# A change to a kernel

A Trainium2 kernel in raw Bass. Each change is traced through the code before it is run; then its result is given, and at the end why.

## The reference

~~~python
import numpy as np
import jax
import jax.numpy as jnp
def _softmax(x, axis=-1):
    return jax.nn.softmax(x, axis=axis)
def _gelu(x):
    return jax.nn.gelu(x, approximate=True)
def _silu(x):
    return jax.nn.silu(x)
def _sigmoid(x):
    return jax.nn.sigmoid(x)
def _layernorm(x, axis=-1, eps=1e-05):
    m = jnp.mean(x, axis=axis, keepdims=True)
    v = jnp.var(x, axis=axis, keepdims=True)
    return (x - m) / jnp.sqrt(v + eps)
def _scatter_add(tgt, idx, src, axis=0):
    return tgt.at[idx].add(src)
def _segment_sum(src, seg, n):
    return jax.ops.segment_sum(src, seg, n)
kernel_name = 'mk_adj_preln_d1_adj_r2_953be4'
def setup_inputs(seed: int=0):
    np.random.seed(seed)
    _w = jnp.asarray
    def _rec_inputs():
        import jax
        import jax.numpy as jnp
        _gk = jax.random.key(seed)
        x = -0.0005207 + 1.001 * jax.random.normal(jax.random.fold_in(_gk, 1), (8192, 128), jnp.float32)
        _a = jax.random.bernoulli(jax.random.fold_in(_gk, 2), 0.00195312, (8192, 8192))
        adj = _a.astype(jnp.int32)
        return (x, adj)
    x, adj = _rec_inputs()
    def _L0_gnn_setup():
        import jax, jax.numpy as jnp
        import numpy as np
        ALPHA = 0.2
        key = jax.random.key(seed)
        k1, k2, k3, k4 = jax.random.split(key, 4)
        N, Fin, Fout = (4096, 128, 128)
        h = jax.random.normal(k1, (N, Fin), dtype=jnp.float32)
        adj = jax.random.randint(k2, (N, N), 0, 2, dtype=jnp.int32)
        wlim = np.sqrt(6.0 / (Fin + Fout)).astype(np.float32)
        W = jax.random.uniform(k3, (Fin, Fout), dtype=jnp.float32, minval=-wlim, maxval=wlim)
        alim = np.sqrt(6.0 / (2 * Fout + 1)).astype(np.float32)
        a = jax.random.uniform(k4, (2 * Fout, 1), dtype=jnp.float32, minval=-alim, maxval=alim)
        return {'h': h, 'adj': adj, 'W': W, 'a': a}
    _L0_gnn_all = _L0_gnn_setup()
    _L0_gnn_in = {k: v for k, v in _L0_gnn_all.items() if k in ('W', 'a')}
    del _L0_gnn_all
    return {'x': x, 'adj': adj, 'L0_gnn_W': _L0_gnn_in['W'], 'L0_gnn_a': _L0_gnn_in['a']}
def reference(x, adj, L0_gnn_W, L0_gnn_a):
    import jax
    import jax.numpy as jnp
    def _L0_gnn_ref(h, adj, W, a):
        import jax, jax.numpy as jnp
        import numpy as np
        ALPHA = 0.2
        Fout = W.shape[1]
        Wh = h @ W
        a1, a2 = (a[:Fout, 0], a[Fout:, 0])
        f1 = Wh @ a1
        f2 = Wh @ a2
        e = jax.nn.leaky_relu(f1[:, None] + f2[None, :], negative_slope=ALPHA)
        e = jnp.where(adj == 0, -jnp.inf, e)
        attention = jax.nn.softmax(e, axis=1)
        h_prime = attention @ Wh
        return h_prime
    h = jnp.maximum(_layernorm(x, axis=-1), 0.0)
    x = x + _L0_gnn_ref(h, adj, L0_gnn_W, L0_gnn_a)
    return x
_drawn_inputs = setup_inputs
def setup_inputs(seed=0):
    import zlib
    import numpy as np
    out = dict(_drawn_inputs(seed))
    spreads = {}
    factors = {}
    for name, (base, spread) in spreads.items():
        noise = np.random.default_rng([zlib.crc32(name.encode()), seed]).standard_normal(out[name].shape)
        drawn = base * np.exp(spread * noise) if base else spread * noise
        out[name] = jnp.asarray(drawn.astype(out[name].dtype))
    for name, factor in factors.items():
        out[name] = (out[name] * factor).astype(out[name].dtype)
    return out
~~~

## The kernel

This version passes the check below. Parts that the changes do not touch are left out, as marked.

~~~python
import math
from contextlib import ExitStack
import concourse.bass as bass
from concourse import mybir
ALU = mybir.AluOpType
ACT = mybir.ActivationFunctionType
AX_X = mybir.AxisListType.X
F32 = mybir.dt.float32
F16 = mybir.dt.float16
BF16 = mybir.dt.bfloat16
U8 = mybir.dt.uint8
U16 = mybir.dt.uint16
I32 = mybir.dt.int32
P = 128
PACK = 4
BANK = 512
CHUNK = PACK * BANK
SLOPE = 0.2
EPS = 1e-5
LOW = 2048.0
NEG = 3.0e38
F2_LIMIT = 6.0
WH_LIMITS = (2.0 ** -8, 2.0 ** 6)
SCALE = 256.0
CAP = 32000.0
CUT = 1.0 - 2.0 ** -11
TOP = 512.0
NORM = 1.01
SECOND = 200.0
SPLIT = 256.0 / SECOND
ABOVE = 0.1
def gat_kernel(nc, x, adj, W, a, out):
    N, D = x.shape
    Fo = W.shape[1]
    NB = N // P
    NQ = NB // PACK
    NC = N // CHUNK
    KC = CHUNK // BANK
    UN = NC * KC
    GC = PACK * NC
    NW = 8
    MR = 4
    AHEAD = 6
    EARLY = 10
    HALF = PACK // 2
    E1 = Fo + 1
    WC = Fo + 2
    LOADS = [(0, 1), (1, 2), (2, 4), (4, 6), (6, 10), (10, 16)]
    BATCHES = [(0, 2), (2, 4), (4, 6), (6, 8), (8, 12), (12, 16)]
    CENTRED = 2
    STATS = {0: (6, 7), 1: (8,), 2: (9, 10), 3: (11,), 4: (12,), 5: (13,), 6: (14,), 7: (15,)}
    ROOTS = {0: 2, 1: 3, 4: 4, 8: 5}
    SECONDS = {0: (2,), 13: (16,), 14: (17, 18), 15: (19, 20, 21)}
    MIXES = {13: (15, 16), 14: (17, 18), 15: (19,)}
    PARTS = {0: (12,), 1: (13,), 2: (14, 15)}
    FIRSTS = {3: 4, 6: 5, 10: 6, 14: 7}
    HALVES = {4: 4, 7: 5, 11: 6, 15: 7}
    assert D == P and Fo == P and N % CHUNK == 0 and GC == NQ and UN == NQ and BATCHES[-1][1] == NQ
    def batch_of(g):
        return next(k for k, (lo, hi) in enumerate(BATCHES) if lo <= g < hi)
    with ExitStack() as ctx:
        def sb(name, shape, dt):
            return ctx.enter_context(nc.sbuf_tensor(name, shape, dt))
        def ps(name, shape, dt):
            return ctx.enter_context(nc.psum_tensor(name, shape, dt))
        def sem(name):
            return ctx.enter_context(nc.semaphore(name))
        xm = sb("xm", [P, NQ, BANK], F32)
        masks = sb("masks", [P, GC, CHUNK], U8)
        wh = sb("wh", [P, NB, WC], F32)
# ... lines 71 to 77 left out
        ident = sb("ident", [P, P], F32)
        wx = sb("wx", [P, WC], F32)
        wt = sb("wt", [P, P], F32)
        a_sb = sb("a_sb", [P, 2], F32)
        a_row = sb("a_row", [2, P], F32)
        cst = sb("cst", [P, 3], F32)
        stats = sb("stats", [P, NB, 3], F32)
# ... lines 85 to 87 left out
        lim = sb("lim", [P, 3], F32)
# ... lines 89 to 94 left out
        acc = ps("acc", [P, 4, BANK], F32)
        stage = ps("stage", [P, 4, BANK], F32)
        s = {n: sem(n) for n in (
# ... lines 98 to 103 left out
            "wtp_ready", "wt_ready", "wap_ready", "wx_ready", "norms_ready",
            "exps_ready", "packed_ready", "e_ready", "rowp_ready", "e_kept", "row_ready",
            "scaled_ready", "high_ready", "pair_ready",
            "second_ready", "mixed", "marked", "lows_scaled", "sums_ready", "inv_ready", "fin_scaled", "limits_ready", "limits_turned", "flag_ready",
            "transposed", "weighted", "used", "acc_done", "acc_free",
            "g_fin", "g_step", "g_shift", "g_probs", "g_tp", "g_t", "g_sums")}
        adj_loaded = [s[f"adj_loaded{c}"] for c in range(NC)]
        adj_second = [s[f"adj_second{c}"] for c in range(NC)]
        first_loaded = [s[f"first_loaded{k}"] for k in range(UN)]
# ... lines 113 to 116 left out
        adj_half = adj.rearrange("(q p s) (c k) -> q c p s k", p=P, s=PACK, k=CHUNK)
        adj_first = adj.rearrange("(q p s) (b k) -> q b p s k", p=P, s=PACK, k=BANK)
        words = masks.bitcast(F32)
        edges4 = masks.bitcast(I32)[:].rearrange("p (c h a) k -> p c h a k", h=2, a=2)
        twos = masks.bitcast(U16)[:].rearrange("p (c h a) k -> p c h a k", h=2, a=2)
        pairv = pairs[:].rearrange("p t (h c) -> p t h c", h=2)
        wtq = wt_ring[:].rearrange("p w (h k) -> p w h k", h=2)
        wtv = wt_ring.bitcast(F16)[:].rearrange("p w (r i h) -> p w r h i", r=PACK, h=2)
        exps = stage[:, 3, 256 - 2 * PACK:256].rearrange("p (r e) -> p r e", e=2)
        packedv = packed.bitcast(F16)[:].rearrange("p t (e h) -> p t e h", h=2)
        split = marks.bitcast(U16)
# ... lines 128 to 136 left out
            def load_x(k):
                lo, hi = LOADS[k]
                sp.dma_start(xm[:, lo:hi, :], x_dram[:, lo:hi, :]).then_inc(x_loaded[k], 16)
# ... lines 140 to 164 left out
        def _(pool):
            def load(q, c, r):
                nc.gpsimd.dma_start(masks[:, c * PACK + r, :], adj_dram[q, r, c]).then_inc(
                    adj_loaded[c] if r < 2 else adj_second[c], 16)
            def load_part(u):
                c, k = u // KC, u % KC
                nc.gpsimd.dma_start(masks[:, c * PACK:(c + 1) * PACK, k * BANK:(k + 1) * BANK],
                                    adj_first[0, u]).then_inc(first_loaded[u], 16)
# ... lines 173 to 178 left out
            for u in range(2, EARLY):
                load_part(u)
            def mix(u):
                c, k = u // KC % NC, u % KC
                if u < UN:
                    pool.wait_ge(first_loaded[u], 16)
                elif k == 0:
                    pool.wait_ge(adj_loaded[c], u // UN * 16)
                pool.wait_ge(s["second_ready"], u + 1)
                sl = slice(k * P, (k + 1) * P)
                nc.gpsimd.tensor_tensor(edges4[:, c, 0, :, sl], edges4[:, c, 0, :, sl], edges4[:, c, 1, :, sl],
                                        ALU.add).then_inc(s["mixed"], 1)
            def normalise(g):
                pool.wait_ge(s["ln_ready"], batch_of(g))
                pool.wait_ge(s["xt_ready"], g - 1)
                for r in range(1, PACK):
                    t = g * PACK + r
                    ins = nc.gpsimd.tensor_scalar(xn[:, g % 2, r * P:(r + 1) * P], xm[:, g, r * P:(r + 1) * P],
                                                  small[:, 5, t:t + 1], small[:, 6, t:t + 1], ALU.mult, ALU.add)
                ins.then_inc(s["xn_pool"], 1)
            def load_half(q, c, h):
                at = c * PACK + HALF * h
                nc.gpsimd.dma_start(masks[:, at:at + HALF, :], adj_half[q, c, :, HALF * h:HALF * (h + 1), :]
                                    ).then_inc(adj_second[c] if h else adj_loaded[c], 16)
            def load_second(n):
                pool.wait_ge(s["mixed"], (n - NC + 1) * KC)
                load_half(n // NC, n % NC, 1)
            def load_first(n):
                pool.wait_ge(s["transposed"], (n - NC + 1) * KC)
                load_half(n // NC, n % NC, 0)
            def scaled(g):
                pool.wait_ge(s["exps_ready"], g + 1)
                nc.gpsimd.tensor_tensor(tmp[:, g % 2, :, 0:Fo], wh[:, g * PACK:(g + 1) * PACK, 0:Fo],
                                        tmp[:, g % 2, :, Fo:E1].to_broadcast([P, PACK, Fo]), ALU.mult
                                        ).then_inc(s["scaled_ready"], 1)
            def sums(q):
                pool.wait_ge(s["acc_free"], (q + 1) * PACK)
                nc.gpsimd.tensor_scalar(fin[:, :, E1:2 * E1], fin[:, :, E1:2 * E1], 1.0 / LOW, None, ALU.mult
                                        ).then_inc(s["lows_scaled"], 1)
                pool.wait_ge(s["lows_scaled"], q + 1)
                nc.gpsimd.tensor_tensor(fin[:, :, 0:E1], fin[:, :, 0:E1], fin[:, :, E1:2 * E1], ALU.add
                                        ).then_inc(s["sums_ready"], 1)
            def outputs(q):
                pool.wait_ge(s["fin_scaled"], q + 1)
                y = xm[:, q, :].rearrange("p (r k) -> p r k", r=PACK)
                nc.gpsimd.tensor_tensor(y, fin[:, :, 0:Fo], y, ALU.add).then_inc(s["rows_done"], PACK)
# ... lines 225 to 230 left out
            load_part(EARLY)
            load_part(EARLY + 1)
            for b in range(UN):
                for u in MIXES.get(b, (b + 2,)):
                    mix(u)
                if b + 4 < NQ:
                    normalise(b + 4)
                if b + 2 < NQ:
# ... lines 239 to 242 left out
                    load_first(FIRSTS[b])
                if b in HALVES:
                    load_second(HALVES[b])
            load_second(2 * NC)
            for n in range(NC - 1, NQ * NC - 2):
                if NC <= n < NQ * NC - NC:
                    load_first(n + NC)
                for k in range(KC):
                    mix((n + 2) * KC + k)
                if n + 2 + NC < NQ * NC:
                    load_second(n + 2 + NC)
                if n >= NC and n % NC == 0:
                    sums(n // NC - 1)
                if n >= NC and n % NC == 2:
                    outputs(n // NC - 1)
            outputs(NQ - 2)
            pool.wait_ge(s["flag_ready"], 1)
            fast = pool.value_load(flag[0:1, 0:1], min_val=0, max_val=1)
            with pool.If(fast):
# ... lines 262 to 272 left out
        def _(pe):
            def x_transposes(g):
                if g < CENTRED:
                    pe.wait_ge(s["xn_dve"], g + 1)
                else:
                    pe.wait_ge(s["xn_ready"], g - CENTRED + 1)
                    pe.wait_ge(s["xn_pool"], g - CENTRED + 1)
                if g:
                    pe.wait_ge(s["ht_ready"], g)
                for r in range(PACK):
                    mm = nc.tensor.transpose(stage[:, 2, r * P:(r + 1) * P], xn[:, g % 2, r * P:(r + 1) * P], ident[:])
                mm.then_inc(s["xt_ready"], 1)
# ... lines 285 to 301 left out
            def spread(bank, first=False):
                for r in range(PACK):
                    column = packed[:, r, 0:1] if first else e_next[:, r:r + 1]
                    mm = nc.tensor.transpose(stage[:, bank, r * P:(r + 1) * P], column.to_broadcast([P, P]), ident[:])
                mm.then_inc(s["rowp_ready"], 1)
            def transposes(b, u):
                c, kk = b // KC, b % KC
                pe.wait_ge(s["mixed"], u + 1)
                for r in range(2):
                    mm = nc.tensor.transpose(stage[:, 0, r * P:(r + 1) * P], words[:, c * PACK + r, kk * P:(kk + 1) * P],
                                             ident[:])
                mm.then_inc(s["transposed"], 1)
            def product(b, r, k):
                w, t = (b * PACK + k) % NW, b * PACK + k
                st, end = b == 0 and k == 0, b == UN - 1 and k == PACK - 1
                def high():
                    return nc.tensor.matmul(acc[:, r, 0:2 * E1], wtv[:, w, r, 1, :], pairv[:, t, :, 0:E1],
                                            start=st, stop=end)
                def lower():
                    return nc.tensor.matmul(acc[:, r, 0:E1], wtv[:, w, r, 0, :], pairv[:, t, 0, 0:E1],
                                            start=False, stop=False)
                if end:
                    lower()
                    mm = high()
                else:
                    high()
                    mm = lower()
                if end and r < PACK - 1:
                    mm.then_inc(s["acc_done"], 1)
                if k == PACK - 1 and r == PACK - 1:
                    mm.then_inc(s["used"], 1)
            def unit(u, b, q):
                pe.wait_ge(s["weighted"], u * PACK + PACK)
                for r in range(PACK):
                    if b == 0:
                        pe.wait_ge(s["acc_free"], q * PACK - PACK + r + 1)
                    for k in range(PACK):
                        product(b, r, k)
            pe.wait_ge(s["ident_ready"], 1)
            pe.wait_ge(s["a_loaded"], 16)
            nc.tensor.matmul(acc[:, 2, 0:2], a_row[:], ident[0:2, 0:2], start=True, stop=True).then_inc(s["at_ready"], 1)
            pe.wait_ge(s["w_loaded"], 16)
            nc.tensor.transpose(stage[:, 0, 0:P], wx[:, 0:Fo], ident[:]).then_inc(s["wtp_ready"], 1)
            pe.wait_ge(s["wt_ready"], 1)
            pe.wait_ge(s["a_kept"], 1)
# ... lines 347 to 358 left out
            for b in range(UN):
                pe.wait_ge(s["pair_ready"], b + 1)
                if b == UN - 1:
                    pe.wait_ge(s["weighted"], UN * PACK)
                    for r in range(PACK):
                        for k in range(PACK):
                            product(b, r, k)
                        if r == 2:
                            pe.wait_ge(s["marked"], b + 2)
                            transposes((b + 2) % UN, b + 2)
                    continue
                for k in range(PACK):
                    pe.wait_ge(s["weighted"], b * PACK + k + 1)
                    for r in range(PACK):
                        if b == 0 and k == 0 and r == 1:
# ... lines 374 to 387 left out
                        spread(3)
                    if k == 2:
                        pe.wait_ge(s["marked"], b + 2)
                        transposes((b + 2) % UN, b + 2)
            with pe.Fori(1, NQ - 1) as q:
                for b in range(UN):
                    pe.wait_ge(s["marked"], q * UN + b + 2)
                    transposes((b + 2) % UN, q * UN + b + 2)
                    unit(q * UN + b, b, q)
                    if b == 2:
                        pe.wait_ge(s["e_kept"], q)
                        pe.wait_ge(s["e_ready"], q + 1)
                        spread(3)
            for b in range(UN):
                if b + 2 < UN:
                    pe.wait_ge(s["marked"], (NQ - 1) * UN + b + 2)
                    transposes(b + 2, (NQ - 1) * UN + b + 2)
                unit((NQ - 1) * UN + b, b, NQ - 1)
                if b == 4:
                    pe.wait_ge(s["limits_ready"], 1)
                    pe.wait_ge(s["e_kept"], NQ - 1)
                    for k in range(3):
# ... lines 410 to 445 left out
        def _(act):
            def normalise(g):
                act.wait_ge(s["ln_ready"], batch_of(g))
                act.wait_ge(s["xt_ready"], g - 1)
                t = g * PACK
                nc.scalar.activation(xn[:, g % 2, 0:P], xm[:, g, 0:P], ACT.Identity, scale=small[:, 5, t:t + 1],
                                     bias=small[:, 6, t:t + 1]).then_inc(s["xn_ready"], 1)
            def relu(g):
                act.wait_ge(s["xt_ready"], g + 1)
                if g >= 2:
                    act.wait_ge(s["whp_ready"], 2 * (g - 1))
                nc.scalar.activation(ht[:, g % 2, :], stage[:, 2, :], ACT.Relu).then_inc(s["ht_ready"], 1)
            def keep(g, h):
                act.wait_ge(s["whp_ready"], 2 * g + h + 1)
                t = g * PACK + 2 * h
                nc.scalar.activation(wh[:, t:t + 2, :],
                                     stage[:, 3, :].rearrange("p (r c) -> p r c", r=2)[:, :, 0:WC], ACT.Copy
                                     ).then_inc(s["wh_ready"], 1)
            def keep_scaled(h):
                act.wait_ge(s["whp_ready"], 2 + h + 1)
                fresh = acc[:, 1, :] if h else stage[:, 3, :]
                for r in range(2):
                    t = PACK + 2 * h + r
                    mm = nc.scalar.activation(wh[:, t, :], fresh[:, r * 256:r * 256 + WC], ACT.Identity,
                                              scale=small[:, 5, t:t + 1])
                mm.then_inc(s["wh_ready"], 1)
            def exponentials(g):
                if g == 0:
                    act.wait_ge(s["cst_ready"], 3)
                if g == 0:
                    act.wait_ge(s["wh_first"], 2)
                else:
                    act.wait_ge(s["wh_ready"], 2 * g)
                if g >= 2:
                    act.wait_ge(s["pair_ready"], g - 1)
                sl = slice(g * PACK, (g + 1) * PACK)
                nc.scalar.activation(exps, wh[:, sl, Fo:WC], ACT.Exp, scale=1.0 - SLOPE, bias=cst[:, 0:1])
                nc.scalar.activation(tmp[:, g % 2, :, Fo:E1], wh[:, sl, E1:WC], ACT.Exp, scale=-1.0,
                                     bias=cst[:, 1:2]).then_inc(s["exps_ready"], 1)
            def unpack(u, b, first=False):
                act.wait_ge(s["transposed"], u + 1)
                if not first or b >= MR:
                    act.wait_ge(s["weighted"], (u + 1 - MR) * PACK)
                nc.scalar.activation(split[:, b % MR, :].rearrange("p (s w) -> p s w", s=PACK),
                                     stage[:, 0, 0:BANK // 2].bitcast(U8).rearrange("p (w s) -> p s w", s=PACK),
                                     ACT.Copy, scale=SPLIT, bias=ABOVE).then_inc(s["marked"], 1)
            def keep_e(q, bank):
                act.wait_ge(s["rowp_ready"], q + 1)
                act.wait_ge(s["weighted"], (q - 1) * UN * PACK)
                nc.scalar.activation(stage[:, bank, :], stage[:, 3, :], ACT.Copy).then_inc(s["e_kept"], 1)
            def second(q, b):
                c, k = b // KC, b % KC
                if isinstance(q, int) and q == 0:
                    act.wait_ge(first_loaded[b], 16)
                elif k == 0:
                    act.wait_ge(adj_second[c], q * 16)
                sl = slice(k * BANK // 2, (k + 1) * BANK // 2)
                nc.scalar.activation(twos[:, c, 1, :, sl], twos[:, c, 1, :, sl], ACT.Copy, scale=SECOND
                                     ).then_inc(s["second_ready"], 1)
            def steady(q, b, more=True):
                unpack(q * UN + b, b)
                if more:
                    second(q + (b + AHEAD) // UN, (b + AHEAD) % UN)
            def evacuate(q):
                act.wait_ge(s["rows_done"], q * PACK)
                for r in range(PACK):
                    if r < PACK - 1:
                        act.wait_ge(s["acc_done"], q * (PACK - 1) + r + 1)
                    else:
                        act.wait_ge(s["used"], (q + 1) * UN)
                    nc.scalar.activation(fin[:, r, :], acc[:, r, 0:2 * E1], ACT.Copy).then_inc(s["acc_free"], 1)
            def divided(q):
                act.wait_ge(s["inv_ready"], q + 1)
                for r in range(PACK):
                    mm = nc.scalar.activation(fin[:, r, 0:Fo], fin[:, r, 0:Fo], ACT.Identity, scale=inv[:, r:r + 1])
                mm.then_inc(s["fin_scaled"], 1)
            def high_part(g):
                act.wait_ge(s["scaled_ready"], g + 1)
                nc.scalar.activation(pairv[:, g * PACK:(g + 1) * PACK, 0, 0:E1], tmp[:, g % 2],
                                     ACT.Copy, scale=1.0 / LOW).then_inc(s["high_ready"], 1)
            def root(k):
                sl = slice(BATCHES[k][0] * PACK, BATCHES[k][1] * PACK)
                if k == 0:
                    act.wait_ge(s["cst_ready"], 3)
                if k == 0:
                    act.wait_ge(s["mean_ready"], CENTRED)
                else:
                    act.wait_ge(s["var_ready"], k)
                nc.scalar.activation(small[:, 4, sl], stats[:, sl, 2], ACT.Ln, scale=1.0 / D, bias=cst[:, 2:3]
                                     ).then_inc(s["log_ready"], 1)
                act.wait_ge(s["log_ready"], k + 1)
                nc.scalar.activation(small[:, 3, sl], small[:, 4, sl], ACT.Exp, scale=-0.5
                                     ).then_inc(s["root_ready"], 1)
# ... lines 539 to 546 left out
            nc.scalar.activation(squares, stage[:, 0, 0:P], ACT.Square,
                                 accum_out=lim[:, 2:3]).then_inc(s["norms_ready"], 1)
            relu(0)
            root(0)
            second(0, 0)
            exponentials(0)
            relu(1)
            root(1)
# ... lines 555 to 557 left out
            keep_scaled(0)
            keep_scaled(1)
            exponentials(1)
            second(0, 1)
            relu(2)
            unpack(1, 1, first=True)
            normalise(3)
            for b in range(UN):
# ... lines 566 to 568 left out
                    keep(b + 2, 0)
                if b in ROOTS and b > 0:
                    root(ROOTS[b])
                for u in SECONDS.get(b, (b + 3,)):
                    second(u // UN, u % UN)
                if b == 0:
                    root(ROOTS[b])
                if b + 3 < NQ:
# ... lines 577 to 580 left out
                if b + 2 < UN:
                    unpack(b + 2, b + 2, first=True)
                if b == 0:
                    second(0, 3)
                if b + 4 < NQ:
                    normalise(b + 4)
            act.wait_ge(s["rowp_ready"], 2)
            nc.scalar.activation(stage[:, 2, :], stage[:, 3, :], ACT.Copy).then_inc(s["e_kept"], 1)
            steady(1, 0)
            steady(1, 1)
            act.wait_ge(s["norms_ready"], 1)
            evacuate(0)
            def group(q, bank):
                for b in range(2, UN):
                    steady(q, b)
                    if b == 6:
                        keep_e(q + 1, bank)
                    if b == 8:
                        divided(q - 1)
                steady(q + 1, 0)
                steady(q + 1, 1)
                evacuate(q)
            with act.Fori(0, (NQ - 2) // 2) as p:
                group(p * 2 + 1, 1)
                group(p * 2 + 2, 2)
            for b in range(2, UN):
                steady(NQ - 1, b, more=b + AHEAD < UN)
                if b == 8:
                    divided(NQ - 2)
            act.wait_ge(s["rows_done"], (NQ - 1) * PACK)
            for r in range(PACK):
# ... lines 612 to 637 left out
        def _(dve):
            steps = [0]
            def then(ins):
                steps[0] += 1
                ins.then_inc(s["dve_step"], 1)
                dve.wait_ge(s["dve_step"], steps[0])
            def statistics(g):
                for k, (lo, hi) in enumerate(LOADS):
                    if lo == g:
                        dve.wait_ge(x_loaded[k], 16)
                for r in range(0, PACK, 2):
                    t = g * PACK + r
                    ins = nc.vector.bn_stats(stats[:, t:t + 2, :].rearrange("p r c -> p (r c)"),
                                             xm[:, g, r * P:(r + 2) * P].rearrange("p (r k) -> p k r", r=2))
                if g < CENTRED:
                    ins.then_inc(s["mean_ready"], 1)
                elif any(hi == g + 1 for lo, hi in BATCHES):
                    ins.then_inc(s["var_ready"], 1)
# ... lines 656 to 673 left out
            def centre(g):
                dve.wait_ge(s["mean_ready"], g + 1)
                for r in range(PACK):
                    t = g * PACK + r
                    ins = nc.vector.tensor_scalar(xn[:, g % 2, r * P:(r + 1) * P], xm[:, g, r * P:(r + 1) * P],
                                                  stats[:, t, 1:2], None, ALU.subtract)
                ins.then_inc(s["xn_dve"], 1)
            def keep_scaled(h):
                dve.wait_ge(s["whp_ready"], h + 1)
                fresh = acc[:, 0, :] if h else stage[:, 3, :]
                rstd = small[:, 5, 2 * h:2 * h + 2].rearrange("p (r o) -> p r o", o=1)
                nc.vector.tensor_tensor(wh[:, 2 * h:2 * h + 2, :],
                                        fresh.rearrange("p (r c) -> p r c", r=2)[:, :, 0:WC],
                                        rstd.to_broadcast([P, 2, WC]), ALU.mult).then_inc(s["wh_first"], 1)
            def pack(g):
                dve.wait_ge(s["exps_ready"], g + 1)
                sl = slice(g * PACK, (g + 1) * PACK)
                then(nc.vector.tensor_scalar(packedv[:, sl, :, 1], exps, CAP, CUT, ALU.min, ALU.mult))
                nc.vector.scalar_tensor_tensor(out=packedv[:, sl, :, 0], in0=exps, scalar=CAP,
                                               in1=packedv[:, sl, :, 1], op0=ALU.min, op1=ALU.subtract
                                               ).then_inc(s["packed_ready"], 1)
            def low_part(g):
                dve.wait_ge(s["high_ready"], g + 1)
                sl = slice(g * PACK, (g + 1) * PACK)
                nc.vector.scalar_tensor_tensor(out=pairv[:, sl, 1, 0:E1], in0=pairv[:, sl, 0, 0:E1],
                                               scalar=-LOW, in1=tmp[:, g % 2], op0=ALU.mult,
                                               op1=ALU.add).then_inc(s["pair_ready"], 1)
            def weights(bank, b, blocks=range(PACK)):
                edges = marks[:, b % MR, :].rearrange("p (s w h) -> p s h w", s=PACK, h=2)
                e_row = stage[:, bank, :].rearrange("p (h k) -> p h k", h=2)
                for k in blocks:
                    t = b * PACK + k
                    nc.vector.scalar_tensor_tensor(out=wtq[:, t % NW], in0=e_row,
                                                   scalar=packed[:, t, 1:2], in1=edges[:, k],
                                                   op0=ALU.max, op1=ALU.mult).then_inc(s["weighted"], 1)
            def first_weights(b):
                dve.wait_ge(s["packed_ready"], b + 1)
                if b == 0:
                    dve.wait_ge(s["rowp_ready"], 1)
                dve.wait_ge(s["marked"], b + 1)
                if b >= 2:
                    dve.wait_ge(s["used"], b - 1)
                weights(1, b, range(0, HALF))
                if b == 0:
                    low_part(b)
                elif b - 1 in ROOTS and b > 1:
                    inverses(ROOTS[b - 1])
                weights(1, b, range(HALF, PACK))
                if b > 0:
                    low_part(b)
            def next_group(q):
                dve.wait_ge(s["rowp_ready"], q)
                nc.vector.tensor_copy(e_next[:], packed[:, bass.ds(q * PACK, PACK), 0]).then_inc(s["e_ready"], 1)
            nc.vector.memset(cst[:, 0:1], float(math.log(SCALE))).then_inc(s["cst_ready"], 1)
            nc.vector.memset(cst[:, 1:2], float(math.log(TOP * LOW) - F2_LIMIT)).then_inc(s["cst_ready"], 1)
            nc.vector.memset(cst[:, 2:3], EPS).then_inc(s["cst_ready"], 1)
            statistics(0)
            centre(0)
# ... lines 732 to 757 left out
            def check():
                dve.wait_ge(s["limits_turned"], 1)
                square_limits = [v * v / (NORM * D) for v in WH_LIMITS]
                then(nc.vector.reduce_max(glim[0:1, :], stage[0:1, 3, 0:3 * P].rearrange("p (k i) -> p k i", k=3), AX_X))
                then(nc.vector.tensor_scalar(gs[0:1, 0:1], glim[0:1, 0:1], glim[0:1, 1:2], F2_LIMIT, ALU.max, ALU.is_le))
                then(nc.vector.tensor_scalar(gs[0:1, 1:2], glim[0:1, 2:3], square_limits[1], gs[0:1, 0:1],
                                             ALU.is_le, ALU.mult))
                nc.vector.tensor_scalar(flag[0:1, :], glim[0:1, 2:3], square_limits[0], gs[0:1, 1:2],
                                        ALU.is_ge, ALU.mult).then_inc(s["flag_ready"], 1)
            def rows(q, bank, more=True):
# ... lines 768 to 770 left out
                for b in range(UN):
# ... lines 772 to 775 left out
                    if b == 6:
                        dve.wait_ge(s["sums_ready"], q)
                        nc.vector.reciprocal(inv[:], fin[:, :, Fo]).then_inc(s["inv_ready"], 1)
                    if b == 8 and not more:
                        check()
            f2 = wh[:, :, E1]
            nc.vector.reduce_max(lim[:, 0:1], f2, AX_X)
            then(nc.vector.tensor_reduce(low[:], f2, AX_X, ALU.min))
            nc.vector.tensor_scalar(lim[:, 1:2], low[:], -1.0, None, ALU.mult).then_inc(s["limits_ready"], 1)
            with dve.Fori(0, (NQ - 2) // 2) as p:
                rows(p * 2 + 1, 2)
# ... lines 787 to 800 left out
            with dve.Else():
                dve.wait_ge(s["row_ready"], NQ)
                dve.wait_ge(s["x_again"], 16)
                GS = 8
# ... lines 805 to 855 left out
_INS = ["x", "adj", "L0_gnn_W", "L0_gnn_a"]
def kernel(**inputs):
# ... lines 858 to 863 left out
    for name in _INS:
        v = _np.ascontiguousarray(inputs[name])
        arrays[f"in_{name}_dram"] = v
        args.append(nc.dram_tensor(f"in_{name}_dram", v.shape, _mybir.dt.from_np(v.dtype), kind="ExternalInput").ap())
    shape = inputs["x"].shape
    args.append(nc.dram_tensor("out_0_dram", shape, _mybir.dt.float32, kind="ExternalOutput").ap())
# ... lines 870 to 873 left out
~~~

## The check

Each version is built for the chip and then run in the instruction-level simulator with its race detector on. The run must end, and the outputs must be finite and agree with the reference within bounds. A version can fail by a data race, a semaphore race, a deadlock, NaN or inf, wrong values, a read of memory that it has not written, or a refusal by the build. The simulator fills memory that was never written with NaN and refuses most reads of bytes that still belong to an earlier tile.

## Change 1, to the kernel above

~~~diff
--- before.py
+++ after.py
@@ -10,6 +10,7 @@
 BF16 = mybir.dt.bfloat16
 U8 = mybir.dt.uint8
 U16 = mybir.dt.uint16
+F8 = mybir.dt.float8e5
 I32 = mybir.dt.int32
 P = 128
 PACK = 4
@@ -21,14 +22,17 @@
 NEG = 3.0e38
 F2_LIMIT = 6.0
 WH_LIMITS = (2.0 ** -8, 2.0 ** 6)
-SCALE = 256.0
-CAP = 32000.0
+SCALE = 0.015
 CUT = 1.0 - 2.0 ** -11
 TOP = 512.0
 NORM = 1.01
 SECOND = 200.0
 SPLIT = 256.0 / SECOND
 ABOVE = 0.1
+ONE8 = 60.0
+APART = 64.0
+PART = 2.0
+PART8 = 256.0 / 30.0
 def gat_kernel(nc, x, adj, W, a, out):
     N, D = x.shape
     Fo = W.shape[1]
@@ -40,7 +44,7 @@
     GC = PACK * NC
     NW = 8
     MR = 4
-    AHEAD = 6
+    LEAD = 3
     EARLY = 10
     HALF = PACK // 2
     E1 = Fo + 1
@@ -50,8 +54,6 @@
     CENTRED = 2
     STATS = {0: (6, 7), 1: (8,), 2: (9, 10), 3: (11,), 4: (12,), 5: (13,), 6: (14,), 7: (15,)}
     ROOTS = {0: 2, 1: 3, 4: 4, 8: 5}
-    SECONDS = {0: (2,), 13: (16,), 14: (17, 18), 15: (19, 20, 21)}
-    MIXES = {13: (15, 16), 14: (17, 18), 15: (19,)}
     PARTS = {0: (12,), 1: (13,), 2: (14, 15)}
     FIRSTS = {3: 4, 6: 5, 10: 6, 14: 7}
     HALVES = {4: 4, 7: 5, 11: 6, 15: 7}
@@ -78,6 +80,7 @@
         ident = sb("ident", [P, P], F32)
         wx = sb("wx", [P, WC], F32)
         wt = sb("wt", [P, P], F32)
+        codes = sb("codes", [P, 2, 2 * BANK], U8)
         a_sb = sb("a_sb", [P, 2], F32)
         a_row = sb("a_row", [2, P], F32)
         cst = sb("cst", [P, 3], F32)
@@ -104,7 +107,7 @@
             "wtp_ready", "wt_ready", "wap_ready", "wx_ready", "norms_ready",
             "exps_ready", "packed_ready", "e_ready", "rowp_ready", "e_kept", "row_ready",
             "scaled_ready", "high_ready", "pair_ready",
-            "second_ready", "mixed", "marked", "lows_scaled", "sums_ready", "inv_ready", "fin_scaled", "limits_ready", "limits_turned", "flag_ready",
+            "second_ready", "mixed", "marked", "mixed4", "doubled", "joined", "taken", "lows_scaled", "sums_ready", "inv_ready", "fin_scaled", "limits_ready", "limits_turned", "flag_ready",
             "transposed", "weighted", "used", "acc_done", "acc_free",
             "g_fin", "g_step", "g_shift", "g_probs", "g_tp", "g_t", "g_sums")}
         adj_loaded = [s[f"adj_loaded{c}"] for c in range(NC)]
@@ -118,6 +121,8 @@
         adj_first = adj.rearrange("(q p s) (b k) -> q b p s k", p=P, s=PACK, k=BANK)
         words = masks.bitcast(F32)
         edges4 = masks.bitcast(I32)[:].rearrange("p (c h a) k -> p c h a k", h=2, a=2)
+        masks8 = masks.bitcast(F8)
+        codes2 = codes.bitcast(U16)
         twos = masks.bitcast(U16)[:].rearrange("p (c h a) k -> p c h a k", h=2, a=2)
         pairv = pairs[:].rearrange("p t (h c) -> p t h c", h=2)
         wtq = wt_ring[:].rearrange("p w (h k) -> p w h k", h=2)
@@ -179,11 +184,8 @@
             for u in range(2, EARLY):
                 load_part(u)
             def mix(u):
-                c, k = u // KC % NC, u % KC
-                if u < UN:
-                    pool.wait_ge(first_loaded[u], 16)
-                elif k == 0:
-                    pool.wait_ge(adj_loaded[c], u // UN * 16)
+                c, k = u // KC, u % KC
+                pool.wait_ge(first_loaded[u], 16)
                 pool.wait_ge(s["second_ready"], u + 1)
                 sl = slice(k * P, (k + 1) * P)
                 nc.gpsimd.tensor_tensor(edges4[:, c, 0, :, sl], edges4[:, c, 0, :, sl], edges4[:, c, 1, :, sl],
@@ -197,12 +199,29 @@
                                                   small[:, 5, t:t + 1], small[:, 6, t:t + 1], ALU.mult, ALU.add)
                 ins.then_inc(s["xn_pool"], 1)
             def load_half(q, c, h):
-                at = c * PACK + HALF * h
-                nc.gpsimd.dma_start(masks[:, at:at + HALF, :], adj_half[q, c, :, HALF * h:HALF * (h + 1), :]
+                to = masks8 if h else masks
+                nc.gpsimd.dma_start(to[:, c * PACK + h:(c + 1) * PACK:2, :], adj_half[q, c, :, h::2, :]
                                     ).then_inc(adj_second[c] if h else adj_loaded[c], 16)
             def load_second(n):
-                pool.wait_ge(s["mixed"], (n - NC + 1) * KC)
+                if n < 2 * NC:
+                    pool.wait_ge(s["mixed"], (n - NC + 1) * KC)
+                else:
+                    pool.wait_ge(s["mixed4"], (n - 2 * NC + 1) * 2)
                 load_half(n // NC, n % NC, 1)
+            def mix4(n, j):
+                c = n % NC
+                if j == 0:
+                    pool.wait_ge(adj_loaded[c], n // NC * 16)
+                    pool.wait_ge(adj_second[c], n // NC * 16)
+                sl = slice(j * 2 * P, (j + 1) * 2 * P)
+                nc.gpsimd.tensor_tensor(edges4[:, c, :, 0, sl], edges4[:, c, :, 0, sl], edges4[:, c, :, 1, sl],
+                                        ALU.add).then_inc(s["mixed4"], 1)
+            def join(n, j):
+                c = n % NC
+                pool.wait_ge(s["doubled"], (n - NC) * 2 + j + 1)
+                sl = slice(j * 2 * P, (j + 1) * 2 * P)
+                nc.gpsimd.tensor_tensor(edges4[:, c, 0, 0, sl], edges4[:, c, 0, 0, sl], edges4[:, c, 1, 0, sl],
+                                        ALU.add).then_inc(s["joined"], 1)
             def load_first(n):
                 pool.wait_ge(s["transposed"], (n - NC + 1) * KC)
                 load_half(n // NC, n % NC, 0)
@@ -231,8 +250,15 @@
             load_part(EARLY)
             load_part(EARLY + 1)
             for b in range(UN):
-                for u in MIXES.get(b, (b + 2,)):
-                    mix(u)
+                if b + 2 < UN:
+                    mix(b + 2)
+                if b == UN - 3:
+                    mix4(NC, 0)
+                if b == UN - 2:
+                    mix4(NC, 1)
+                    join(NC, 0)
+                if b == UN - 1:
+                    join(NC, 1)
                 if b + 4 < NQ:
                     normalise(b + 4)
                 if b + 2 < NQ:
@@ -243,18 +269,21 @@
                     load_first(FIRSTS[b])
                 if b in HALVES:
                     load_second(HALVES[b])
-            load_second(2 * NC)
             for n in range(NC - 1, NQ * NC - 2):
                 if NC <= n < NQ * NC - NC:
                     load_first(n + NC)
-                for k in range(KC):
-                    mix((n + 2) * KC + k)
+                mix4(n + 2, 0)
+                mix4(n + 2, 1)
                 if n + 2 + NC < NQ * NC:
                     load_second(n + 2 + NC)
+                if n == NC - 1:
+                    load_second(2 * NC)
                 if n >= NC and n % NC == 0:
                     sums(n // NC - 1)
                 if n >= NC and n % NC == 2:
                     outputs(n // NC - 1)
+                join(n + 2, 0)
+                join(n + 2, 1)
             outputs(NQ - 2)
             pool.wait_ge(s["flag_ready"], 1)
             fast = pool.value_load(flag[0:1, 0:1], min_val=0, max_val=1)
@@ -311,6 +340,11 @@
                     mm = nc.tensor.transpose(stage[:, 0, r * P:(r + 1) * P], words[:, c * PACK + r, kk * P:(kk + 1) * P],
                                              ident[:])
                 mm.then_inc(s["transposed"], 1)
+            def transpose4(b, joined):
+                c, kk = b // KC, b % KC
+                pe.wait_ge(s["joined"], joined)
+                nc.tensor.transpose(stage[:, 0, 0:P], words[:, c * PACK, kk * P:(kk + 1) * P], ident[:]
+                                    ).then_inc(s["transposed"], 1)
             def product(b, r, k):
                 w, t = (b * PACK + k) % NW, b * PACK + k
                 st, end = b == 0 and k == 0, b == UN - 1 and k == PACK - 1
@@ -318,7 +352,7 @@
                     return nc.tensor.matmul(acc[:, r, 0:2 * E1], wtv[:, w, r, 1, :], pairv[:, t, :, 0:E1],
                                             start=st, stop=end)
                 def lower():
-                    return nc.tensor.matmul(acc[:, r, 0:E1], wtv[:, w, r, 0, :], pairv[:, t, 0, 0:E1],
+                    return nc.tensor.matmul(acc[:, r, E1:2 * E1], wtv[:, w, r, 0, :], pairv[:, t, 0, 0:E1],
                                             start=False, stop=False)
                 if end:
                     lower()
@@ -330,13 +364,20 @@
                     mm.then_inc(s["acc_done"], 1)
                 if k == PACK - 1 and r == PACK - 1:
                     mm.then_inc(s["used"], 1)
-            def unit(u, b, q):
+            def turn(q, b):
+                pe.wait_ge(s["taken"], (q - 1) * UN + b + LEAD)
+                transpose4((b + LEAD) % UN, (q - 1) * UN // 2 + (b + LEAD) // 2 + 1)
+            def unit(u, b, q, last=False):
+                if b > 0 and not (last and b + LEAD >= UN):
+                    turn(q, b)
                 pe.wait_ge(s["weighted"], u * PACK + PACK)
                 for r in range(PACK):
                     if b == 0:
                         pe.wait_ge(s["acc_free"], q * PACK - PACK + r + 1)
                     for k in range(PACK):
                         product(b, r, k)
+                    if b == 0 and r == 1:
+                        turn(q, b)
             pe.wait_ge(s["ident_ready"], 1)
             pe.wait_ge(s["a_loaded"], 16)
             nc.tensor.matmul(acc[:, 2, 0:2], a_row[:], ident[0:2, 0:2], start=True, stop=True).then_inc(s["at_ready"], 1)
@@ -363,9 +404,9 @@
                     for r in range(PACK):
                         for k in range(PACK):
                             product(b, r, k)
-                        if r == 2:
-                            pe.wait_ge(s["marked"], b + 2)
-                            transposes((b + 2) % UN, b + 2)
+                        if r >= 2:
+                            pe.wait_ge(s["taken"], r - 1)
+                            transpose4(r - 1, (r - 1) // 2 + 1)
                     continue
                 for k in range(PACK):
                     pe.wait_ge(s["weighted"], b * PACK + k + 1)
@@ -388,21 +429,19 @@
                         spread(3)
                     if k == 2:
                         pe.wait_ge(s["marked"], b + 2)
-                        transposes((b + 2) % UN, b + 2)
+                        if b + 2 < UN:
+                            transposes(b + 2, b + 2)
+                        else:
+                            transpose4(0, 1)
             with pe.Fori(1, NQ - 1) as q:
                 for b in range(UN):
-                    pe.wait_ge(s["marked"], q * UN + b + 2)
-                    transposes((b + 2) % UN, q * UN + b + 2)
                     unit(q * UN + b, b, q)
                     if b == 2:
                         pe.wait_ge(s["e_kept"], q)
                         pe.wait_ge(s["e_ready"], q + 1)
                         spread(3)
             for b in range(UN):
-                if b + 2 < UN:
-                    pe.wait_ge(s["marked"], (NQ - 1) * UN + b + 2)
-                    transposes(b + 2, (NQ - 1) * UN + b + 2)
-                unit((NQ - 1) * UN + b, b, NQ - 1)
+                unit((NQ - 1) * UN + b, b, NQ - 1, last=True)
                 if b == 4:
                     pe.wait_ge(s["limits_ready"], 1)
                     pe.wait_ge(s["e_kept"], NQ - 1)
@@ -493,19 +532,39 @@
                 act.wait_ge(s["rowp_ready"], q + 1)
                 act.wait_ge(s["weighted"], (q - 1) * UN * PACK)
                 nc.scalar.activation(stage[:, bank, :], stage[:, 3, :], ACT.Copy).then_inc(s["e_kept"], 1)
-            def second(q, b):
+            def second(b):
                 c, k = b // KC, b % KC
-                if isinstance(q, int) and q == 0:
-                    act.wait_ge(first_loaded[b], 16)
-                elif k == 0:
-                    act.wait_ge(adj_second[c], q * 16)
+                act.wait_ge(first_loaded[b], 16)
                 sl = slice(k * BANK // 2, (k + 1) * BANK // 2)
                 nc.scalar.activation(twos[:, c, 1, :, sl], twos[:, c, 1, :, sl], ACT.Copy, scale=SECOND
                                      ).then_inc(s["second_ready"], 1)
-            def steady(q, b, more=True):
-                unpack(q * UN + b, b)
-                if more:
-                    second(q + (b + AHEAD) // UN, (b + AHEAD) % UN)
+            def double(c, j, mixed):
+                act.wait_ge(s["mixed4"], mixed)
+                sl = slice(j * BANK, (j + 1) * BANK)
+                nc.scalar.activation(twos[:, c, 1, 0, sl], twos[:, c, 1, 0, sl], ACT.Copy, scale=2.0
+                                     ).then_inc(s["doubled"], 1)
+            def take(q, b):
+                act.wait_ge(s["transposed"], q * UN + b + 1)
+                nc.scalar.activation(codes2[:, b % 2, :].rearrange("p (s w) -> p s w", s=PACK),
+                                     stage[:, 0, 0:P].bitcast(U8).rearrange("p (w s) -> p s w", s=PACK),
+                                     ACT.Copy, scale=APART).then_inc(s["taken"], 1)
+            def part(q, b):
+                act.wait_ge(s["taken"], (q - 1) * UN + b + 1)
+                act.wait_ge(s["weighted"], (q * UN + b + 1 - MR) * PACK)
+                for h, scale in ((0, PART), (1, PART8)):
+                    mm = nc.scalar.activation(
+                        split[:, b % MR, :].rearrange("p (s a w) -> p a s w", s=PACK, a=2)[:, h],
+                        codes[:, b % 2, :].rearrange("p (s w h) -> p h s w", s=PACK, h=2)[:, h],
+                        ACT.Copy, scale=scale, bias=ABOVE)
+                mm.then_inc(s["marked"], 1)
+            def steady(q, b, last=False):
+                if not (last and b + LEAD >= UN):
+                    take(q + (b + LEAD) // UN, (b + LEAD) % UN)
+                if b % KC in (1, 2) and not (last and (b + 7) // KC >= NC):
+                    k, j = (b + 7) // KC, b % KC - 1
+                    double(k % NC, j, q * 2 * NC + (k - NC) * 2 + j + 1)
+                if not (last and b + LEAD >= UN):
+                    part(q + (b + LEAD) // UN, (b + LEAD) % UN)
             def evacuate(q):
                 act.wait_ge(s["rows_done"], q * PACK)
                 for r in range(PACK):
@@ -548,7 +607,7 @@
                                  accum_out=lim[:, 2:3]).then_inc(s["norms_ready"], 1)
             relu(0)
             root(0)
-            second(0, 0)
+            second(0)
             exponentials(0)
             relu(1)
             root(1)
@@ -558,7 +617,7 @@
             keep_scaled(0)
             keep_scaled(1)
             exponentials(1)
-            second(0, 1)
+            second(1)
             relu(2)
             unpack(1, 1, first=True)
             normalise(3)
@@ -569,8 +628,10 @@
                     keep(b + 2, 0)
                 if b in ROOTS and b > 0:
                     root(ROOTS[b])
-                for u in SECONDS.get(b, (b + 3,)):
-                    second(u // UN, u % UN)
+                if b + (2 if b == 0 else 3) < UN:
+                    second(b + (2 if b == 0 else 3))
+                elif b >= UN - 2:
+                    double(0, b - UN + 2, b - UN + 3)
                 if b == 0:
                     root(ROOTS[b])
                 if b + 3 < NQ:
@@ -581,31 +642,35 @@
                 if b + 2 < UN:
                     unpack(b + 2, b + 2, first=True)
                 if b == 0:
-                    second(0, 3)
+                    second(3)
                 if b + 4 < NQ:
                     normalise(b + 4)
+            take(1, 0)
             act.wait_ge(s["rowp_ready"], 2)
             nc.scalar.activation(stage[:, 2, :], stage[:, 3, :], ACT.Copy).then_inc(s["e_kept"], 1)
-            steady(1, 0)
-            steady(1, 1)
+            part(1, 0)
+            take(1, 1)
+            double(1, 0, 3)
+            part(1, 1)
             act.wait_ge(s["norms_ready"], 1)
             evacuate(0)
+            take(1, 2)
+            double(1, 1, 4)
+            part(1, 2)
             def group(q, bank):
-                for b in range(2, UN):
+                for b in range(UN):
                     steady(q, b)
+                    if b == 4:
+                        keep_e(q + 1, bank)
                     if b == 6:
-                        keep_e(q + 1, bank)
-                    if b == 8:
                         divided(q - 1)
-                steady(q + 1, 0)
-                steady(q + 1, 1)
                 evacuate(q)
             with act.Fori(0, (NQ - 2) // 2) as p:
                 group(p * 2 + 1, 1)
                 group(p * 2 + 2, 2)
-            for b in range(2, UN):
-                steady(NQ - 1, b, more=b + AHEAD < UN)
-                if b == 8:
+            for b in range(UN):
+                steady(NQ - 1, b, last=True)
+                if b == 6:
                     divided(NQ - 2)
             act.wait_ge(s["rows_done"], (NQ - 1) * PACK)
             for r in range(PACK):
@@ -688,9 +753,9 @@
             def pack(g):
                 dve.wait_ge(s["exps_ready"], g + 1)
                 sl = slice(g * PACK, (g + 1) * PACK)
-                then(nc.vector.tensor_scalar(packedv[:, sl, :, 1], exps, CAP, CUT, ALU.min, ALU.mult))
-                nc.vector.scalar_tensor_tensor(out=packedv[:, sl, :, 0], in0=exps, scalar=CAP,
-                                               in1=packedv[:, sl, :, 1], op0=ALU.min, op1=ALU.subtract
+                then(nc.vector.tensor_scalar(packedv[:, sl, :, 1], exps, CUT / LOW, None, ALU.mult))
+                nc.vector.scalar_tensor_tensor(out=packedv[:, sl, :, 0], in0=packedv[:, sl, :, 1], scalar=-LOW,
+                                               in1=exps, op0=ALU.mult, op1=ALU.add
                                                ).then_inc(s["packed_ready"], 1)
             def low_part(g):
                 dve.wait_ge(s["high_ready"], g + 1)
@@ -705,7 +770,7 @@
                     t = b * PACK + k
                     nc.vector.scalar_tensor_tensor(out=wtq[:, t % NW], in0=e_row,
                                                    scalar=packed[:, t, 1:2], in1=edges[:, k],
-                                                   op0=ALU.max, op1=ALU.mult).then_inc(s["weighted"], 1)
+                                                   op0=ALU.max, op1=ALU.min).then_inc(s["weighted"], 1)
             def first_weights(b):
                 dve.wait_ge(s["packed_ready"], b + 1)
                 if b == 0:
@@ -724,7 +789,7 @@
             def next_group(q):
                 dve.wait_ge(s["rowp_ready"], q)
                 nc.vector.tensor_copy(e_next[:], packed[:, bass.ds(q * PACK, PACK), 0]).then_inc(s["e_ready"], 1)
-            nc.vector.memset(cst[:, 0:1], float(math.log(SCALE))).then_inc(s["cst_ready"], 1)
+            nc.vector.memset(cst[:, 0:1], float(math.log(SCALE * LOW))).then_inc(s["cst_ready"], 1)
             nc.vector.memset(cst[:, 1:2], float(math.log(TOP * LOW) - F2_LIMIT)).then_inc(s["cst_ready"], 1)
             nc.vector.memset(cst[:, 2:3], EPS).then_inc(s["cst_ready"], 1)
             statistics(0)
@@ -779,7 +844,7 @@
                     if b == 8 and not more:
                         check()
             f2 = wh[:, :, E1]
-            nc.vector.reduce_max(lim[:, 0:1], f2, AX_X)
+            nc.vector.tensor_reduce(lim[:, 0:1], wh[:, :, Fo:WC], mybir.AxisListType.XY, ALU.max)
             then(nc.vector.tensor_reduce(low[:], f2, AX_X, ALU.min))
             nc.vector.tensor_scalar(lim[:, 1:2], low[:], -1.0, None, ALU.mult).then_inc(s["limits_ready"], 1)
             with dve.Fori(0, (NQ - 2) // 2) as p:
~~~

### Trace

1. Hunks in order.
 - Constants: `F8` added, SCALE 0.015, CAP removed, ONE8/APART/PART/PART8 added, AHEAD replaced by LEAD=3. SECONDS and MIXES are removed.
 - New SBUF `codes` [P,2,1024] U8 and new semaphores `mixed4`, `doubled`, `joined`, `taken`. New views `masks8`, `codes2`.
 - Pool: `mix` serves group 0 only. `load_half` takes even or odd rows. `mix4` and `join` are added and the loops reordered.
 - PE: `transpose4` and `turn` added, `lower()` now targets acc columns E1:2*E1.
 - Act: `double`, `take`, `part`, a new `steady`, new preamble and tail.
 - DVE: new `pack`, `min` instead of `mult`, a new exp bias, and a limit over two columns.

2. Sizes: N=8192, so NQ=16, NC=KC=4, UN=16. Edges of q≥1: even rows land as byte 1. Odd rows are cast to float8e5 through `masks8`, where 1.0 is 0x3C = 60. `mix4` forms row0+row1 and row2+row3, giving {0,1,60,61}. `double` multiplies u16 words of row 2 by 2: at most 0x3D3D*2 = 0x7A7A, with no carry between bytes. `join` gives a0+60a1+2a2+120a3, at most 183. Could the int32 add overflow with the top byte at 180 or more? It does, and the Trainium skill (GPSIMD engine) says such an add with all operands of one 32-bit integer dtype is exact and wrapping, so the bytes survive.

3. Can the fp32 transpose meet a NaN or inf pattern? That needs top byte 0x7F or 0xFF. The reachable bytes are 0–3, 60–63, 120–123, 180–183, so none.

4. Decoding. `take` writes byte*64 as u16: 64(a0+2a2)+3840(a1+2a3), and 3840 is 15*256. The low byte is in {0,64,128,192}, the high byte in {0,15,30,45}. `part` scales the low by 2 and the high by 256/30: {0,128,256,384}+0.1. The low mark byte is 128 for a0/a1, the high one 1 for a2/a3. In `"p (s a w)"` a=0 holds rows 0 and 2, a=1 rows 1 and 3. `edges` reads `(s w h)`, with h the byte and w=a*128+i, so rows are h*2+a. The rows match. In group 0, `unpack` still gives 0/1 bytes.

5. `min` with 1 or 128 instead of a product: does 1.0 clip? The packed fp32 is below 1.0 while its high half is below 0x3F80, fp16 1.875. The high part is 0.015*exp(0.8f)*CUT; at f=6 it is 1.82. `lim[:, 0:1]` now covers `wh[:, :, Fo:WC]`, both columns, and the flag leaves the fast path above 6. With f of standard deviation near 0.7 nothing clips. Mask 0 gives 0 as the values are positive.

6. Scaling of the low half. Bias log(SCALE*LOW) makes exps LOW times the weight. High is exps*CUT/LOW, low is exps-LOW*high, thus LOW times the residual. `lower()` multiplies it by the high value part and adds into E1:2*E1, which holds other terms also scaled by LOW, and `sums` divides by LOW. Consistent. The first high() with start covers 0:2*E1, and at the end lower precedes the stop. The second pack instruction reads the first's output after `then`.

7. Row 1 hazard: group 0 transposes read rows 0 and 1, and `load_second(4)` now writes rows 1 and 3 after waiting only `mixed`≥4. Is row 1 still being read? Pool earlier ran `load_first(4)` at b=3, which waits `transposed`≥4; HALVES has it at b=4. The other pairs are 6/7, 10/11, 14/15. Pool has always waited for transposed first, so row 1 is free. Later, rows 1 and 3 are read only by mix4: load_second(8) waits mixed4≥2, load_second(9) waits 4. Rows 0 and 2: load_first(8) waits transposed≥20, behind join and double.

8. Counts at the seam. Pool b=13 mix4(4,0), b=14 mix4(4,1) and join(4,0), b=15 join(4,1). Act doubles at b=14 on mixed4≥1 and at b=15 on 2. PE b=14 does transpose4(0,1), transposed 17; b=15 r=2 waits taken≥1, r=3 waits taken≥2, transposed 18 and 19. Act takes units 16 and 17 before evacuate(0), unit 18 after it. Unit (1,0) on PE gets two acc_free, finishes r=1, then turn waits taken≥3. No cycle.

9. A middle trip, q=1. Steady(1,0) takes unit 19 on transposed 20. Pool n=4 waits transposed 20 before mix4(6); Act double at b=1 waits mixed4≥5. turn(1,1) needs joined≥3, join(5,0), from n=3, with doubles 3 and 4 from the preamble. At b=13, turn needs joined 9, and chunk 8's first double is at b=9 with mixed4≥9, reached at n=6 after transposed 28 from turn(1,8). outputs(0) in that trip needs `divided` at b=6. All are earlier events.

10. Group edge: steady(q,15) takes (q+1,2) after turn(q,15), then evacuate waits used. turn(q+1,0) waits taken 16q+3, already given. Last group: takes stop after b=12, doubles at b=1,2,5,6, and Pool's last mix4 is 63. PE stops turning after b=12. Counts agree.

11. Reuse. From unit 17 on, bank 0 is overwritten only after `taken` of the previous unit; units 1 to 16 wait for `marked`. A mark slot waits weighted (u+1-4)*4, its unit of four earlier. A codes slot is rewritten by take two units later; in between, the next unit's `part` waits for its own `taken`, whose increment comes behind the slot's `part` on the same Act queue, which the Trainium skill calls strict FIFO, so that wait shows the read complete before the write. `part` reads after `taken`.

12. Legality: the int32 to fp8 cast is issued from GpSimd, where casting is allowed. `(q - 1) * UN // 2` in turn uses floor division on a loop value; the Trainium skill does not say how it is lowered. keep_e at b=4 waits PE's spread after unit 2, with marks ready to unit 7. Lines of rows, of the Else branch and the remaining SBUF tensors are left out; `codes` adds 2 KiB.

13. Forecast. No printed line breaks values or order. The riskiest new access is load_second's write into row 1, closed by `pool.wait_ge(s["transposed"], (n - NC + 1) * KC)` in the earlier load_first. Residual risk is the symbolic division and unseen lines. A pass is expected.

Verdict before the run: it passes the check (chance of passing: 77 in 100).

### Result

The version passed the check. It also gave the right result on a Trainium2 chip.

## Why change 1 passed

A near version deadlocked:

~~~text
DeadlockException: Deadlock detected!
simulate(): machine quiescent with 6 timeline(s) still parked — deadlock:
  The program has branches, so an instruction said to be still to come may never run.
  Core 0: ACT is stuck at I-5397 (Activation, kernel.py:544): mixed4 (Sem171) is 120 and must be >= 121. Everything found on this core that adds to it has run; PL I-1110 (TensorTensor, kernel.py:217) is the last in program order.
  Core 0: SP is stuck at I-95 (DMACopy, kernel.py:159): rows_done (Sem135) is 60 and must be >= 61. DVE I-6602 (TensorScalarPtr, kernel.py:860) would add 1, but comes 22 instructions after I-6574, where DVE is stuck; 7 more instructions would add to it.
[cut]
~~~

From that version to this one:

~~~diff
--- before.py
+++ after.py
@@ -561,5 +561,5 @@
                 if not (last and b + LEAD >= UN):
                     take(q + (b + LEAD) // UN, (b + LEAD) % UN)
-                if b % KC in (1, 2) and not (last and b + 7 >= 2 * UN // 2 + 1):
+                if b % KC in (1, 2) and not (last and (b + 7) // KC >= NC):
                     k, j = (b + 7) // KC, b % KC - 1
                     double(k % NC, j, q * 2 * NC + (k - NC) * 2 + j + 1)
~~~

The easiest place to break is the tail of the group loop on Act, where `steady` works ahead of the adjacency still to come. Pool issues `mix4(n + 2, 0)` and `mix4(n + 2, 1)` for n = 3 to 61, after `mix4(NC, 0)` and `mix4(NC, 1)`. That is chunks 4 to 63, two increments each, so `mixed4` ends at 120.

In the last group (q = 15), `double` waits for `q * 2 * NC + (k - NC) * 2 + j + 1`: 117 and 118 at b = 1 and 2, 119 and 120 at b = 5 and 6. At b = 9, k = 4 names a chunk of a group that does not exist, and the target would be 121. The guard `not (last and (b + 7) // KC >= NC)` skips b = 9, since 16 // 4 = 4, and also b = 10.

The near version tested `b + 7 >= 2 * UN // 2 + 1`, which is 17. It skips b = 10 but lets b = 9 through, where b + 7 is 16. The message shows exactly that: `mixed4` "is 120 and must be >= 121", with every adder run. SP's wait for `rows_done` 61 is likely a consequence of the Act stall. The deciding rule, that a wait must not exceed all increments ever made, comes from the code's counts and the message.

The trace in hindsight. The forecast was right. Step 10 decided it: doubles at b = 1, 2, 5, 6 and a last `mix4` of chunk 63 give targets up to 120 against 120 increments. Steps 7 to 9 recount correctly, including transposed 28 from turn(1,8) and joined 9 at b = 13. Step 12 left the lowering of `(q - 1) * UN // 2`, the unseen lines of `rows` and the remaining SBUF total open. The pass settles for the simulator that the build accepts them and that these inputs give the right values; the correct chip run supports the same for the chip. The fallback in `dve.Else()` is not shown to have run.

To carry over. When a software pipeline's lookahead is changed, evaluate each wait's target in the last group at every trip its guard admits, and compare it with the total number of increments the producer ever makes; a guard off by one trip asks for one too many.
